# A change to a kernel

A Trainium2 kernel in raw Bass for eight cores. Each change is traced through the code before it is run; then its result is given, and at the end why.

## The inputs

From the reference program:

~~~python
kernel_name = 'mk_seq_postln_d1_jaxref_1024_1cb6d5'
def setup_inputs(seed: int = 0):
    np.random.seed(seed)
    _w = jnp.asarray
    def _L0_attn_setup():
        import jax, jax.numpy as jnp
        import numpy as np
        NUM_HEADS = 16
        key = jax.random.key(seed)
        kx, kq, kk, kv = jax.random.split(key, 4)
        N, S, D = (2, 4096, 1024)
        scale = 1.0 / np.sqrt(D)
        x = jax.random.normal(kx, (N, S, D), dtype=jnp.float32)
        Wq = jax.random.normal(kq, (D, D), dtype=jnp.float32) * scale
        Wk = jax.random.normal(kk, (D, D), dtype=jnp.float32) * scale
        Wv = jax.random.normal(kv, (D, D), dtype=jnp.float32) * scale
        return {'x': x, 'Wq': Wq, 'Wk': Wk, 'Wv': Wv}
    _L0_attn_in = _L0_attn_setup()
    def _L0_ffn_setup():
        import jax, jax.numpy as jnp
        import numpy as np
        HIDDEN = 1024
        NUM_EXPERTS = 16
        TOP_K = 6
        EPS = 1e-10
        key = jax.random.key(seed)
        k1, k2, k3, k4 = jax.random.split(key, 4)
        tokens = jax.random.normal(k1, (4, 2048, HIDDEN), dtype=jnp.float32)
        bound = 1.0 / np.sqrt(HIDDEN)
        router_w = jax.random.uniform(k2, (NUM_EXPERTS, HIDDEN), jnp.float32, -bound, bound)
        router_b = jax.random.uniform(k3, (NUM_EXPERTS,), jnp.float32, -bound, bound)
        expert_w = jax.random.normal(k4, (NUM_EXPERTS, HIDDEN, HIDDEN), dtype=jnp.float32) / np.sqrt(HIDDEN)
        return {'tokens': tokens, 'router_w': router_w, 'router_b': router_b, 'expert_w': expert_w}
    _L0_ffn_in = _L0_ffn_setup()
    _d = {
        "L0_attn_x": _L0_attn_in["x"],
        "L0_attn_Wq": _L0_attn_in["Wq"],
        "L0_attn_Wk": _L0_attn_in["Wk"],
        "L0_attn_Wv": _L0_attn_in["Wv"],
        "L0_ffn_router_w": _L0_ffn_in["router_w"],
        "L0_ffn_router_b": _L0_ffn_in["router_b"],
        "L0_ffn_expert_w": _L0_ffn_in["expert_w"],
    }
    _x0 = _d["L0_attn_x"]
    _d["L0_attn_x"] = jax.random.normal(jax.random.fold_in(jax.random.key(seed), 1), (4, 4096, 1024), dtype=_x0.dtype)
    del _x0
    return _d
~~~

## The kernel

This version passes the check below.

~~~python
import numpy as np
import ml_dtypes
import concourse.bass as bass
import concourse.mybir as mybir
from concourse.bass_utils import run_bass_kernel_spmd
dt = mybir.dt
AF = mybir.ActivationFunctionType
ALU = mybir.AluOpType
AX = mybir.AxisListType
BF16 = ml_dtypes.bfloat16
D = 1024
SQ = 4096
TOK = 2048
NE = 16
CH = 8
NPAIR = 8
NSEC = SQ // 512
NKC = SQ // 128
NQB = TOK // 256
NT = TOK // 128
WPB = NKC // 2
LEAD = 3
NWIN = NPAIR * NQB * WPB
EPS_LN = 1e-5
EPS_MOE = 1e-10
ABSENT = 256.0
SLOTS = 64
NPE = NE // 2
NU = NPE * NT
VW = 66
RING = 6
class Line:
    def __init__(self, sem):
        self.sem = sem
        self.n = 0
        self.fns = []
        self.passed = {}
    def do(self, fn):
        self.fns.append(fn)
    def tick(self, fn):
        self.n += 1
        self.fns.append(lambda e: fn(e).then_inc(self.sem, 1))
        return (self.sem, self.n)
    def wait(self, token):
        if token is None:
            return
        sem, v = token
        if self.passed.get(id(sem), 0) >= v:
            return
        self.passed[id(sem)] = v
        self.fns.append(lambda e: e.wait_ge(sem, v))
def build():
    nc = bass.Bass("TRN2", target_bir_lowering=False)
    d_xs = nc.dram_tensor("xs", [NSEC, 128, 4096], dt.float32, kind="ExternalInput").ap()
    d_xtm = nc.dram_tensor("xtm", [TOK, D], dt.float32, kind="ExternalInput").ap()
    d_wp = nc.dram_tensor("wp", [NPAIR, 128, 3072], dt.float32, kind="ExternalInput").ap()
    d_rw = nc.dram_tensor("rw", [128, CH * NE], dt.float32, kind="ExternalInput").ap()
    d_rb = nc.dram_tensor("rb", [128, 2 * NE], dt.float32, kind="ExternalInput").ap()
    d_ew = nc.dram_tensor("ew", [NE, 128, CH * D], dt.float32, kind="ExternalInput").ap()
    d_cb = nc.dram_tensor("cb", [128, 384], dt.bfloat16, kind="ExternalInput").ap()
    d_ci = nc.dram_tensor("ci", [128, 144], dt.float32, kind="ExternalInput").ap()
    d_y = nc.dram_tensor("y", [TOK, D], dt.float32, kind="ExternalOutput").ap()
    cms = []
    def alloc(name, shape, dtype, psum=False):
        cm = nc.psum_tensor(name, shape, dtype) if psum else nc.sbuf_tensor(name, shape, dtype)
        cms.append(cm)
        return cm.__enter__()
    def mksem(name):
        cm = nc.semaphore(name)
        cms.append(cm)
        return cm.__enter__()
    CB = alloc("s_CB", [128, 384], dt.bfloat16)
    CI = alloc("s_CI", [128, 144], dt.float32)
    idb, before, ones = CB[:, 0:128], CB[:, 128:256], CB[:, 256:384]
    rwb = alloc("s_rwb", [128, CH * NE], dt.bfloat16)
    rb2 = alloc("s_rb2", [128, 2 * NE], dt.float32)
    XT = alloc("s_XT", [128, NSEC * 4096], dt.bfloat16)
    ACC = alloc("s_ACC", [128, NT * D], dt.float32)
    KV = alloc("s_KV", [128, 2 * (SQ + NKC * 2 * VW + TOK)], dt.bfloat16)
    WP = alloc("s_WP", [128, 2 * 3072], dt.bfloat16)
    PR = alloc("s_PR", [128, RING * 1024], dt.bfloat16)
    X1B = alloc("s_X1B", [128, 2 * D], dt.bfloat16)
    OB = alloc("s_OB", [128, 264], dt.float32)
    TMP = alloc("s_TMP", [128, 256], dt.float32)
    RZ = alloc("s_RZ", [128, 4], dt.float32)
    GT = alloc("s_GT", [128, NT * NE], dt.float32)
    RK = alloc("s_RK", [128, NT * NE], dt.float32)
    CNT = alloc("s_CNT", [1, NT * NE], dt.float32)
    G3 = alloc("s_G3", [128, NT * NE * 3], dt.bfloat16)
    SB = alloc("s_SB", [128, 2 * NE], dt.bfloat16)
    GR = alloc("s_GR", [128, 2 * NE], dt.float32)
    GS = alloc("s_GS", [128, 4], dt.float32)
    OGS = alloc("s_OGS", [128, 1], dt.float32)
    FLG = alloc("s_FLG", [1, 2 * NPE], dt.int32)
    EP2 = alloc("s_EP2", [128, NT], dt.float32)
    ST = alloc("s_ST", [128, 12], dt.float32)
    MV = alloc("s_MV", [128, NT * 2], dt.float32)
    LV = alloc("s_LV", [128, NT], dt.float32)
    RS = alloc("s_RS", [128, NT], dt.float32)
    LG = alloc("s_LG", [128, 32], dt.float32)
    EX = alloc("s_EX", [128, 32], dt.float32)
    SL = alloc("s_SL", [128, 32], dt.float32)
    M8 = alloc("s_M8", [128, 16], dt.float32)
    SM = alloc("s_SM", [128, 20], dt.float32)
    PS = alloc("s_PS", [128, 4096], dt.float32, psum=True)
    def bank(i, w=512):
        return PS[:, i * 512: i * 512 + w]
    def kt_buf(c):
        return KV[:, (c % 2) * SQ: (c % 2 + 1) * SQ]
    VOFF = 2 * SQ
    VSZ = NKC * 2 * VW
    def v_buf(c):
        return KV[:, VOFF + (c % 2) * VSZ: VOFF + (c % 2 + 1) * VSZ]
    QOFF = VOFF + 2 * VSZ
    def q_buf(c):
        return KV[:, QOFF + (c % 2) * TOK: QOFF + (c % 2 + 1) * TOK]
    def w_buf(c, m):
        o = (c % 2) * 3072 + m * 1024
        return WP[:, o: o + 1024]
    def xsec(s):
        return XT[:, s * 4096: (s + 1) * 4096]
    def acc(t, lo=0, hi=D):
        return ACC[:, t * D + lo: t * D + hi]
    EWB = [XT[:, 16384:24576], XT[:, 24576:32768], KV[:, 0:8192], KV[:, 8192:16384]]
    gC = mksem("gC")
    gK = mksem("gK")
    gX = [mksem(f"gX{s}") for s in range(NSEC)]
    gW = [mksem("gW0"), mksem("gW1")]
    gE = [mksem(f"gE{i}") for i in range(4)]
    yA = [mksem(f"yA{i}") for i in range(NQB)]
    yO = mksem("yO")
    T = Line(mksem("tS"))
    V = Line(mksem("vS"))
    S = Line(mksem("sS"))
    G = Line(mksem("pS"))
    Y = Line(mksem("yS"))
    def load(line, dst, src, sem):
        line.do(lambda e: e.dma_start(out=dst, in_=src).then_inc(sem, 16))
    def vdrain():
        V.do(lambda v: v.drain())
    w_tok = {}
    x_tok = {}
    def load_w(c, gate=None):
        G.wait(gate)
        load(G, WP[:, (c % 2) * 3072: (c % 2 + 1) * 3072], d_wp[c], gW[c % 2])
        for m in range(3):
            w_tok[(c, m)] = (gW[c % 2], 16 * (c // 2 + 1))
    load(G, WP[:, 0:1024], d_wp[0][:, 0:1024], gK)
    w_tok[(0, 0)] = (gK, 16)
    for s in range(NSEC):
        load(G, xsec(s), d_xs[s], gX[s])
        x_tok[s] = (gX[s], 16)
        if s == 0:
            load(G, WP[:, 1024:3072], d_wp[0][:, 1024:3072], gW[0])
            w_tok[(0, 1)] = w_tok[(0, 2)] = (gW[0], 16)
    load_w(1)
    load(G, rwb[:, :], d_rw, gC)
    load(G, CB[:, :], d_cb, gC)
    load(G, CI[:, :], d_ci, gC)
    load(G, rb2[:, :], d_rb, gC)
    const_tok = (gC, 64)
    x0_tok = {}
    Y.wait(x_tok[NSEC - 2])
    for t in range(NT):
        load(Y, acc(t), d_xtm[t * 128:(t + 1) * 128, :], yA[t // 2])
        x0_tok[t // 2] = (yA[t // 2], 32)
    V.do(lambda v: v.memset(KV[:, VOFF:VOFF + 2 * VSZ], 1.0))
    vdrain()
    free = {b: [] for b in range(8)}
    fill_banks = [[7, 2, 3]]
    fu = [0]
    k_tok, q_tok, v_tok = {}, {}, {}
    unfinished = [False]
    def claim(b):
        for tok in free[b]:
            T.wait(tok)
    def fill_bank():
        b = fill_banks[0][fu[0] % len(fill_banks[0])]
        fu[0] += 1
        claim(b)
        return b
    def unit_kq(c, s, m):
        b = fill_bank()
        T.wait(w_tok[(c, m)])
        T.wait(x_tok[s])
        for dc in range(CH):
            def mm(t, dc=dc):
                return t.matmul(bank(b), w_buf(c, m)[:, dc * 128:(dc + 1) * 128],
                                xsec(s)[:, dc * 512:(dc + 1) * 512],
                                start=(dc == 0), stop=(dc == CH - 1))
            unfinished[0] = dc < CH - 1
            if dc < CH - 1:
                T.do(mm)
            else:
                done = T.tick(mm)
            if dc < CH - 1:
                yield 1
        V.wait(done)
        dst = (kt_buf(c) if m == 0 else q_buf(c))[:, s * 512:(s + 1) * 512]
        tok = V.tick(lambda v: v.tensor_copy(dst, bank(b)))
        free[b] = [tok]
        (k_tok if m == 0 else q_tok)[(c, s)] = tok
        yield 1
    def unit_v(c, s):
        b = fill_bank()
        T.wait(w_tok[(c, 2)])
        T.wait(x_tok[s])
        for tt in range(4):
            for dc in range(CH):
                def mm(t, dc=dc, tt=tt):
                    return t.matmul(
                        PS[:, b * 512 + tt * 128: b * 512 + (tt + 1) * 128],
                        xsec(s)[:, dc * 512 + tt * 128: dc * 512 + (tt + 1) * 128],
                        w_buf(c, 2)[:, dc * 128:(dc + 1) * 128],
                        start=(dc == 0), stop=(dc == CH - 1))
                if (tt, dc) != (3, CH - 1):
                    T.do(mm)
                else:
                    done = T.tick(mm)
                unfinished[0] = (tt, dc) != (3, CH - 1)
                if dc % 4 == 3 and unfinished[0]:
                    yield 1
        V.wait(done)
        dst = v_buf(c).rearrange("p (k h w) -> p k h w", h=2, w=VW)[:, s * 4:(s + 1) * 4, :, 0:64]
        src = bank(b).rearrange("p (k h w) -> p k h w", h=2, w=64)
        tok = V.tick(lambda v: v.tensor_copy(dst, src))
        free[b] = [tok]
        v_tok[(c, s)] = tok
        yield 1
    def run(unit):
        for _ in unit:
            pass
    act = {}
    pending = []
    def fill(steps):
        while steps > 0:
            if not pending:
                break
            if next(pending[0], None) is None:
                pending.pop(0)
                continue
            steps -= 1
            if not unfinished[0]:
                break
    def next_up(units):
        i = 1 if unfinished[0] else 0
        pending[i:i] = units
    def settle():
        while unfinished[0]:
            next(pending[0])
    def need(table, key):
        while key not in table:
            if next(pending[0], None) is None:
                pending.pop(0)
        return table[key]
    order = [(0, qb, 4 * s + 2 * k) for s in range(NSEC) for qb in range(LEAD) for k in range(2)]
    order += [(c, qb, 2 * w) for c in range(NPAIR) for qb in range(NQB) for w in range(WPB)
              if c > 0 or qb >= LEAD]
    NLEAD = LEAD * WPB
    def slot_of(n):
        return n % 2 if n < NLEAD + 2 else (n - NLEAD - 2) % 3
    def acc_bank(c, qb):
        return (6, 4, 5)[qb] if c == 0 and qb < LEAD else 6
    def scores(n):
        c, qb, kc = order[n]
        i = slot_of(n)
        claim(2 * i)
        claim(2 * i + 1)
        T.wait(need(k_tok, (c, kc // 4)))
        T.wait(need(q_tok, (c, qb // 2)))
        for k in range(2):
            for h in range(2):
                def mm(t, h=h, k=k):
                    rows = slice(h * 64, (h + 1) * 64)
                    o = (2 * i + h) * 512 + k * 256
                    return t.matmul(PS[:, o:o + 256],
                                    kt_buf(c)[rows, (kc + k) * 128:(kc + k + 1) * 128],
                                    q_buf(c)[rows, qb * 256:(qb + 1) * 256],
                                    start=True, stop=True, tile_position=(h * 64, 0))
                if (k, h) == (1, 1):
                    done = T.tick(mm)
                else:
                    T.do(mm)
        S.wait(done)
        act[n] = S.tick(lambda s: s.activation(
            PR[:, (n % RING) * 1024:(n % RING + 1) * 1024],
            PS[:, i * 1024:(i + 1) * 1024], AF.Exp, bias=-3.0, scale=0.125))
        free[2 * i] = free[2 * i + 1] = [act[n]]
    def values(n):
        c, qb, kc = order[n]
        T.wait(act[n])
        T.wait(need(v_tok, (c, kc // 4)))
        ab = acc_bank(c, qb)
        if kc == 0:
            claim(ab)
        for k in range(2):
            for h in range(2):
                for q in range(2):
                    def mm(t, h=h, q=q, k=k):
                        o = ab * 512 + (h * 2 + q) * VW
                        p = (n % RING) * 1024 + h * 512 + k * 256 + q * 128
                        v0 = ((kc + k) * 2 + h) * VW
                        return t.matmul(PS[:, o:o + 65], PR[:, p:p + 128],
                                        v_buf(c)[:, v0:v0 + 65],
                                        start=(kc + k == 0 and h == 0 and q == 0),
                                        stop=(kc + k == NKC - 1), skip_group_check=True)
                    if kc + k == NKC - 1 and h == 1 and q == 1:
                        epilogue(c, qb, T.tick(mm))
                    else:
                        T.do(mm)
    epi_tok = {}
    def epilogue(c, qb, done):
        ob = OB[:, :]
        vdrain()
        V.wait(done)
        ab = acc_bank(c, qb)
        tok = V.tick(lambda v: v.tensor_copy(
            ob.rearrange("p (g w) -> p g w", w=VW)[:, :, 0:65],
            bank(ab, 264).rearrange("p (g w) -> p g w", w=VW)[:, :, 0:65]))
        free[ab] = [tok]
        epi_tok[(c, qb)] = tok
        V.wait(x0_tok[qb])
        o = ob.rearrange("p (h q w) -> p h q w", h=2, w=VW)
        rz = RZ[:, :].rearrange("p (h q) -> p h q", h=2)
        tmp = TMP[:, :].rearrange("p (h q w) -> p h q w", h=2, w=64)
        a = ACC[:, qb * 2 * D:(qb + 1) * 2 * D].rearrange("p (q w) -> p q w", q=2)
        vdrain()
        V.do(lambda v: v.reciprocal(rz, o[:, :, :, 64]))
        vdrain()
        for h in range(2):
            V.do(lambda v, h=h: v.tensor_tensor(
                tmp[:, h], o[:, h, :, 0:64],
                rz[:, h].unsqueeze(2).to_broadcast([128, 2, 64]), ALU.mult))
        vdrain()
        for h in range(2):
            lo = (2 * c + h) * 64
            V.do(lambda v, h=h, lo=lo: v.tensor_tensor(
                a[:, :, lo:lo + 64], tmp[:, h], a[:, :, lo:lo + 64], ALU.add))
    x1_tok, x1t_tok, gate_tok, mv_tok, rs_tok = {}, {}, {}, {}, {}
    def mv(t, k):
        return MV[:, t * 2 + k: t * 2 + k + 1]
    def stats(t):
        vdrain()
        for k in range(2):
            V.do(lambda v, k=k: v.bn_stats(ST[:, k * 6:(k + 1) * 6], acc(t, k * 512, (k + 1) * 512)))
        vdrain()
        mv_tok[t] = V.tick(lambda v: v.bn_aggr(MV[:, t * 2: t * 2 + 2], ST[:, :]))
    def rstd(t, n):
        S.wait(mv_tok[t + n - 1])
        var = MV[:, t * 2:(t + n) * 2].rearrange("p (i k) -> p i k", k=2)[:, :, 1]
        S.do(lambda s: s.activation(LV[:, t:t + n], var, AF.Ln, bias=eps_ap[:, :], scale=1.0))
        S.do(lambda s: s.drain())
        tok = S.tick(lambda s: s.activation(RS[:, t:t + n], LV[:, t:t + n], AF.Exp,
                                            bias=0.0, scale=-0.5))
        for i in range(n):
            rs_tok[t + i] = tok
    eps_ap = alloc("s_eps", [128, 1], dt.float32)
    V.do(lambda v: v.memset(eps_ap[:, :], EPS_LN))
    def x1b(t):
        return XT[:, t * D:(t + 1) * D]
    def x1t(t):
        return X1B[:, (t % 2) * D:(t % 2 + 1) * D]
    def normal1(t):
        V.wait(rs_tok[t])
        V.do(lambda v: v.tensor_scalar(x1b(t), acc(t), mv(t, 0), RS[:, t:t + 1],
                                       ALU.subtract, ALU.mult))
        x1_tok[t] = V.tick(lambda v: v.tensor_scalar(acc(t), acc(t), mv(t, 0), RS[:, t:t + 1],
                                                     ALU.subtract, ALU.mult))
    def turn1(t, half):
        T.wait(x1_tok[t])
        T.wait(const_tok)
        b = fill_bank()
        for cc in range(4):
            def mm(t_, cc=cc):
                d0 = (half * 4 + cc) * 128
                return t_.matmul(PS[:, b * 512 + cc * 128: b * 512 + (cc + 1) * 128],
                                 x1b(t)[:, d0:d0 + 128], idb, start=True, stop=True)
            if cc < 3:
                T.do(mm)
            else:
                done = T.tick(mm)
        unfinished[0] = False
        V.wait(done)
        dst = x1t(t)[:, half * 512:(half + 1) * 512]
        x1t_tok[t] = V.tick(lambda v: v.tensor_copy(dst, bank(b)))
        free[b] = [x1t_tok[t]]
        yield 1
    lg_tok = {}
    ex_tok = {}
    later = {}
    step = [0]
    def at(m, fn):
        later.setdefault(m, []).append(fn)
    def logits(qb):
        b = fill_bank()
        T.wait(x1t_tok[qb * 2 + 1])
        for i in range(2):
            t = qb * 2 + i
            for dc in range(CH):
                def mm(t_, t=t, i=i, dc=dc):
                    return t_.matmul(PS[:, b * 512 + i * NE: b * 512 + (i + 1) * NE],
                                     x1t(t)[:, dc * 128:(dc + 1) * 128],
                                     rwb[:, dc * NE:(dc + 1) * NE],
                                     start=(dc == 0), stop=(dc == CH - 1))
                if (i, dc) != (1, CH - 1):
                    T.do(mm)
                else:
                    done = T.tick(mm)
        V.wait(done)
        V.wait(const_tok)
        V.wait(ex_tok[qb - 1] if qb else None)
        assert qb == 0 or qb - 1 in gate_tok
        free[b] = [V.tick(lambda v: v.tensor_tensor(LG[:, :], bank(b, 2 * NE), rb2[:, :], ALU.add))]
        l3 = LG[:, :].rearrange("p (i e) -> p i e", i=2)
        vdrain()
        V.do(lambda v: v.reduce_max(SM[:, 0:2], l3, axis=AX.X))
        vdrain()
        lg_tok[qb] = V.tick(lambda v: v.tensor_tensor(
            l3, l3, SM[:, 0:2].unsqueeze(2).to_broadcast([128, 2, NE]), ALU.subtract))
        pieces = gating(qb)
        at(step[0] + 2, lambda: router_exp(qb))
        for k in range(4):
            at(step[0] + 3 + k, lambda: next(pieces))
        at(step[0] + 7, lambda: next_up([ranks(qb)]))
        yield 1
    def router_exp(qb):
        S.wait(lg_tok[qb])
        ex_tok[qb] = S.tick(lambda s: s.activation(EX[:, :], LG[:, :], AF.Exp, bias=0.0, scale=1.0))
    def gating(qb):
        V.wait(ex_tok[qb])
        e3 = EX[:, :].rearrange("p (i e) -> p i e", i=2)
        s3 = SL[:, :].rearrange("p (i e) -> p i e", i=2)
        m3 = M8[:, :].rearrange("p (i k) -> p i k", i=2)
        def sm(k):
            return SM[:, k * 2:(k + 1) * 2]
        def wide(ap):
            return ap.unsqueeze(2).to_broadcast([128, 2, NE])
        V.do(lambda v: v.reduce_sum(sm(1), e3, axis=AX.X))
        for i in range(2):
            V.do(lambda v, i=i: v.max(M8[:, i * 8:(i + 1) * 8], EX[:, i * NE:(i + 1) * NE]))
        vdrain()
        yield
        V.do(lambda v: v.reciprocal(sm(2), sm(1)))
        V.do(lambda v: v.reduce_sum(sm(3), m3[:, :, 0:6], axis=AX.X))
        V.do(lambda v: v.tensor_tensor(s3, e3, m3[:, :, 5:6].to_broadcast([128, 2, NE]), ALU.is_ge))
        vdrain()
        V.do(lambda v: v.tensor_tensor(sm(4), sm(3), sm(2), ALU.mult))
        vdrain()
        V.do(lambda v: v.tensor_scalar(sm(5), sm(4), EPS_MOE, None, ALU.add))
        vdrain()
        V.do(lambda v: v.reciprocal(sm(6), sm(5)))
        vdrain()
        V.do(lambda v: v.tensor_tensor(sm(7), sm(4), sm(6), ALU.mult))
        V.do(lambda v: v.tensor_tensor(sm(8), sm(2), sm(6), ALU.mult))
        vdrain()
        yield
        V.do(lambda v: v.tensor_scalar(EP2[:, qb * 2:(qb + 1) * 2], sm(7), EPS_MOE, None, ALU.mult))
        V.do(lambda v: v.tensor_scalar(sm(9), sm(7), EPS_MOE, None, ALU.max))
        vdrain()
        V.do(lambda v: v.reciprocal(sm(1), sm(9)))
        vdrain()
        V.do(lambda v: v.tensor_tensor(sm(3), sm(8), sm(1), ALU.mult))
        vdrain()
        V.do(lambda v: v.tensor_tensor(e3, e3, wide(sm(3)), ALU.mult))
        vdrain()
        g3 = GT[:, qb * 32:(qb + 1) * 32].rearrange("p (i e) -> p i e", i=2)
        V.do(lambda v: v.tensor_tensor(g3, s3, e3, ALU.mult))
        V.do(lambda v: v.tensor_copy(SB[:, :], SL[:, :]))
        yield
        vdrain()
        g = GT[:, qb * 32:(qb + 1) * 32]
        parts = G3[:, qb * 96:(qb + 1) * 96].rearrange("p (e k) -> p e k", k=3)
        V.do(lambda v: v.tensor_copy(parts[:, :, 0], g))
        vdrain()
        V.do(lambda v: v.tensor_tensor(GR[:, :], g, parts[:, :, 0], ALU.subtract))
        vdrain()
        V.do(lambda v: v.tensor_copy(parts[:, :, 1], GR[:, :]))
        vdrain()
        V.do(lambda v: v.tensor_tensor(GR[:, :], GR[:, :], parts[:, :, 1], ALU.subtract))
        vdrain()
        gate_tok[qb] = V.tick(lambda v: v.tensor_copy(parts[:, :, 2], GR[:, :]))
        vdrain()
        yield
    rank_tok = {}
    def ranks(qb):
        T.wait(gate_tok[qb])
        b = fill_bank()
        T.do(lambda t: t.matmul(bank(b, 32), before, SB[:, :], start=True, stop=True))
        done = T.tick(lambda t: t.matmul(PS[:, b * 512 + 32:b * 512 + 64], ones, SB[:, :],
                                         start=True, stop=True))
        unfinished[0] = False
        V.wait(done)
        V.do(lambda v: v.scalar_tensor_tensor(RK[:, qb * 32:(qb + 1) * 32], SL[:, :], -ABSENT,
                                              bank(b, 32), ALU.mult, ALU.add))
        rank_tok[qb] = V.tick(lambda v: v.tensor_copy(
            CNT[:, qb * 32:(qb + 1) * 32], PS[0:1, b * 512 + 32:b * 512 + 64]))
        free[b] = [rank_tok[qb]]
        vdrain()
        if qb == NQB - 1:
            at(step[0] + 2, flags)
        yield 1
    e_tok, eps_tok = {}, {}
    p_tok, pt_tok, gs_tok, xs_tok, e_end, hi_tok, lo_tok, sc_tok = ({} for _ in range(8))
    YB, GB, OB2, MB = (0, 1, 2), 4, (3, 6), 7
    def load_e(e, gates=()):
        for gate in gates:
            G.wait(gate)
        load(G, EWB[e % 4], d_ew[e], gE[e % 4])
        e_tok[e] = (gE[e % 4], 16 * (e // 4 + 1))
    def put(u):
        return WP[:, 4096 + (u % 3) * 128: 4096 + (u % 3 + 1) * 128]
    def xs(u):
        return WP[:, (u % 3) * 1024:(u % 3 + 1) * 1024]
    def pts(u):
        return PR[:, 4096 + (u % 4) * 128: 4096 + (u % 4 + 1) * 128]
    def hi(u):
        return PR[:, (u % 2) * 1024:(u % 2 + 1) * 1024]
    def lo(u):
        return PR[:, 2048 + (u % 2) * 1024: 2048 + (u % 2 + 1) * 1024]
    OXS, OPUT, OPT = WP[:, 3072:4096], WP[:, 4480:4608], PR[:, 4608:4736]
    OX, OG3 = WP[:, 4608:5632], WP[:, 5632:5638]
    def put_op(v, dst, rank, first):
        return v.tensor_tensor(
            dst.rearrange("p (i s) -> p i s", i=2),
            CI[:, first:first + SLOTS].unsqueeze(1).to_broadcast([128, 2, SLOTS]),
            rank.unsqueeze(2).to_broadcast([128, 2, SLOTS]),
            ALU.is_equal)
    def turn_mms(gates, m):
        o = MB * 512
        mms = []
        for i in range(2):
            c = slice(i * 64, (i + 1) * 64)
            mms.append(lambda t_, c=c, i=i: t_.matmul(
                PS[c, o:o + 128], m[:, c], idb, start=True, stop=True, tile_position=(0, i * 64)))
        for i in range(2):
            c = slice(i * 64, (i + 1) * 64)
            mms.append(lambda t_, c=c, i=i: t_.matmul(
                PS[c, o + 128:o + 131], m[:, c], gates[:, i * 3:(i + 1) * 3], start=True, stop=True,
                tile_position=(0, i * 64)))
        return mms
    def gather_mms(x, m):
        mms = []
        for dc in range(CH):
            for i in range(2):
                def mm(t_, dc=dc, i=i):
                    o = GB * 512 + dc * 128
                    return t_.matmul(PS[i * 64:(i + 1) * 64, o:o + 128],
                                     x[:, dc * 128 + i * 64: dc * 128 + (i + 1) * 64], m,
                                     start=True, stop=True, tile_position=(0, i * 64))
                mms.append(mm)
        return mms
    def expert_mms(p, jh, b, x):
        mms = []
        for dc in range(CH):
            for i in range(2):
                def mm(t_, dc=dc, i=i):
                    w = EWB[(2 * p + i) % 4]
                    return t_.matmul(PS[i * 64:(i + 1) * 64, b * 512:(b + 1) * 512],
                                     x[:, dc * 128 + i * 64: dc * 128 + (i + 1) * 64],
                                     w[:, dc * D + jh * 512: dc * D + (jh + 1) * 512],
                                     start=(dc == 0), stop=(dc == CH - 1),
                                     tile_position=(0, i * 64))
                mms.append(mm)
        return mms
    def back_mms(jh, m, high, low):
        mms = []
        for k, y in enumerate((high, low)):
            for i in range(2):
                def mm(t_, k=k, y=y, i=i):
                    return t_.matmul(PS[i * 64:(i + 1) * 64, OB2[jh] * 512:(OB2[jh] + 1) * 512],
                                     m[:, i * 64:(i + 1) * 64], y[:, jh * 512:(jh + 1) * 512],
                                     start=(k == 0), stop=(k == 1), tile_position=(0, i * 64))
                mms.append(mm)
        return mms
    def all_mms(mms):
        for mm in mms[:-1]:
            T.do(mm)
        return T.tick(mms[-1])
    seq = ([(0, t) for t in range(12)] + [(1, t) for t in range(8)]
           + [(0, t) for t in range(12, NT)] + [(1, t) for t in range(8, NT)]
           + [(p, t) for p in range(2, NPE) for t in range(NT)])
    def place(u):
        p, t = seq[u]
        V.wait(rank_tok[t // 2])
        V.wait(const_tok)
        V.wait(xs_tok.get(u - 3))
        p_tok[u] = V.tick(lambda v: put_op(
            v, put(u), RK[:, t * NE + 2 * p: t * NE + 2 * p + 2], 0))
    def gather(u):
        p, t = seq[u]
        T.wait(p_tok[u])
        T.wait(const_tok)
        claim(MB)
        done = all_mms(turn_mms(G3[:, (t * NE + 2 * p) * 3:(t * NE + 2 * p + 2) * 3], put(u)))
        S.wait(done)
        S.wait(sc_tok.get((u - 4, 1)))
        pt_tok[u] = S.tick(lambda s: s.activation(pts(u), bank(MB, 128), AF.Copy, bias=0.0, scale=1.0))
        V.wait(pt_tok[u])
        V.wait(hi_tok.get((u - 4, 1)))
        gs_tok[u] = V.tick(lambda v: v.reduce_sum(
            GS[:, u % 4:u % 4 + 1], PS[:, MB * 512 + 128: MB * 512 + 131], axis=AX.X))
        free[MB] = [gs_tok[u]]
        claim(GB)
        claim(GB + 1)
        done = all_mms(gather_mms(x1b(t), put(u)))
        S.wait(done)
        S.wait(e_end.get(u - 3))
        xs_tok[u] = S.tick(lambda s: s.activation(xs(u), PS[:, GB * 512: GB * 512 + 1024], AF.Copy,
                                                  bias=0.0, scale=1.0))
        free[GB] = free[GB + 1] = [xs_tok[u]]
    def run_expert(u):
        p, t = seq[u]
        T.wait(xs_tok[u])
        T.wait(e_tok[2 * p])
        T.wait(e_tok[2 * p + 1])
        for jh in range(2):
            b = YB[(2 * u + jh) % 3]
            h = slice(jh * 512, (jh + 1) * 512)
            claim(b)
            done = e_end[u] = all_mms(expert_mms(p, jh, b, xs(u)))
            S.wait(done)
            S.wait(gs_tok[u])
            S.wait(sc_tok.get((u - 2, 1)))
            hi_tok[(u, jh)] = S.tick(lambda s, h=h, b=b: s.activation(
                hi(u)[:, h], bank(b), AF.Copy, bias=0.0, scale=GS[:, u % 4:u % 4 + 1]))
            V.wait(hi_tok[(u, jh)])
            V.wait(sc_tok.get((u - 2, 1)))
            lo_tok[(u, jh)] = V.tick(lambda v, h=h, b=b: v.scalar_tensor_tensor(
                lo(u)[:, h], bank(b), GS[:, u % 4:u % 4 + 1], hi(u)[:, h], ALU.mult, ALU.subtract))
            free[b] = [lo_tok[(u, jh)]]
    def put_back(u):
        p, t = seq[u]
        T.wait(pt_tok[u])
        for jh in range(2):
            T.wait(lo_tok[(u, jh)])
            claim(OB2[jh])
            sc_tok[(u, jh)] = all_mms(back_mms(jh, pts(u), hi(u), lo(u)))
            V.wait(sc_tok[(u, jh)])
            V.wait(eps_tok.get(t))
            a = acc(t, jh * 512, (jh + 1) * 512)
            tok = V.tick(lambda v, a=a, jh=jh: v.tensor_tensor(a, bank(OB2[jh]), a, ALU.add))
            free[OB2[jh]] = [tok]
        if p == 0:
            S.wait(tok)
            eps_tok[t] = S.tick(lambda s: s.activation(acc(t), acc(t), AF.Identity,
                                                       bias=EP2[:, t:t + 1], scale=1.0))
    flag_tok = []
    def flags():
        cnt = CNT[:, :].rearrange("o (t p i) -> o p t i", t=NT, i=2)
        def row(ap):
            return ap.rearrange("o (p t) -> o p t", t=NT)
        mx, over, bits = TMP[0:1, 0:NU], OB[0:1, 0:NU], OB[0:1, NU:2 * NU]
        V.do(lambda v: v.tensor_reduce(row(mx), cnt, axis=AX.X, op=ALU.max))
        vdrain()
        V.do(lambda v: v.tensor_scalar(over, mx, SLOTS + 0.5, None, ALU.is_gt))
        vdrain()
        V.do(lambda v: v.reduce_sum(EX[0:1, 0:NPE], row(over), axis=AX.X))
        V.do(lambda v: v.tensor_tensor(
            row(bits), row(over), CI[0:1, 128:128 + NT].unsqueeze(1).to_broadcast([1, NPE, NT]),
            ALU.mult))
        vdrain()
        V.do(lambda v: v.reduce_sum(EX[0:1, NPE:2 * NPE], row(bits), axis=AX.X))
        vdrain()
        flag_tok.append(V.tick(lambda v: v.tensor_copy(FLG[:, :], EX[0:1, 0:2 * NPE])))
    oT, oV, oS, oE, oP, oA = (mksem(n) for n in ("oT", "oV", "oS", "oE", "oP", "oA"))
    many_reg, tile_reg = {}, []
    def spill(p, u):
        h0, l0 = hi(u + 1), lo(u + 1)
        weights = [e_tok[2 * p], e_tok[2 * p + 1]]
        banks_free = [tok for b in range(8) for tok in free[b]]
        back = sc_tok[(u - 1, 1)]
        for line in (T, V, S):
            line.wait(flag_tok[0])
        def many(e):
            if id(e) not in many_reg:
                many_reg[id(e)] = e.alloc_register(f"many{len(many_reg)}")
            e.reg_load(many_reg[id(e)], FLG[0:1, p:p + 1])
            return many_reg[id(e)]
        def tensor(e):
            n = many(e)
            with e.If_ne(n, 0):
                for sem, v in banks_free + weights:
                    e.wait_ge(sem, v)
                with e.Fori(0, n):
                    e.wait_ge(oV, 1)
                    for mm in turn_mms(OG3, OPUT) + gather_mms(OX, OPUT):
                        ins = mm(e)
                    ins.then_inc(oT, 1)
                    e.wait_ge(oS, 1)
                    for mm in expert_mms(p, 0, YB[0], OXS) + expert_mms(p, 1, YB[1], OXS):
                        ins = mm(e)
                    ins.then_inc(oT, 1)
                    e.wait_ge(oV, 3)
                    for mm in back_mms(0, OPT, h0, l0) + back_mms(1, OPT, h0, l0):
                        ins = mm(e)
                    ins.then_inc(oT, 1)
                    e.wait_ge(oV, 4)
                    e.sem_inc(oE, 1)
                    e.wait_ge(oP, 1)
                    e.sem_clear(oP)
        def vector(e):
            n = many(e)
            with e.If_ne(n, 0):
                e.drain()
                if not tile_reg:
                    tile_reg.extend([e.alloc_register("tiles"), e.alloc_register("tile")])
                e.reg_load(tile_reg[0], FLG[0:1, NPE + p:NPE + p + 1])
                for t in range(NT):
                    e.reg_alu(tile_reg[1], tile_reg[0], 1 << t, ALU.bitwise_and)
                    with e.If_ne(tile_reg[1], 0):
                        one_tile(e, t)
        def one_tile(e, t):
            e.tensor_copy(OX, x1b(t))
            e.tensor_copy(OG3, G3[:, (t * NE + 2 * p) * 3:(t * NE + 2 * p + 2) * 3])
            put_op(e, OPUT, RK[:, t * NE + 2 * p: t * NE + 2 * p + 2], SLOTS).then_inc(oV, 1)
            e.wait_ge(oS, 1)
            e.reduce_sum(OGS[:, :], PS[:, MB * 512 + 128: MB * 512 + 131],
                         axis=AX.X).then_inc(oV, 1)
            e.wait_ge(oS, 2)
            for jh in range(2):
                h = slice(jh * 512, (jh + 1) * 512)
                ins = e.scalar_tensor_tensor(l0[:, h], bank(YB[jh]), OGS[:, :], h0[:, h],
                                             ALU.mult, ALU.subtract)
            ins.then_inc(oV, 1)
            e.wait_ge(oT, 3)
            for jh in range(2):
                a = acc(t, jh * 512, (jh + 1) * 512)
                ins = e.tensor_tensor(a, bank(OB2[jh]), a, ALU.add)
            ins.then_inc(oV, 1)
            e.wait_ge(oE, 2)
            for sem in (oT, oV, oS, oE):
                e.sem_clear(sem)
            e.sem_inc(oP, 1)
            e.sem_inc(oA, 1)
        def scalar(e):
            n = many(e)
            with e.If_ne(n, 0):
                e.wait_ge(*back)
                with e.Fori(0, n):
                    e.wait_ge(oT, 1)
                    e.activation(OPT, bank(MB, 128), AF.Copy, bias=0.0, scale=1.0)
                    e.activation(OXS, PS[:, GB * 512: GB * 512 + 1024], AF.Copy, bias=0.0,
                                 scale=1.0).then_inc(oS, 1)
                    e.wait_ge(oT, 2)
                    e.wait_ge(oV, 2)
                    for jh in range(2):
                        h = slice(jh * 512, (jh + 1) * 512)
                        ins = e.activation(h0[:, h], bank(YB[jh]), AF.Copy, bias=0.0,
                                           scale=OGS[:, :])
                    ins.then_inc(oS, 1)
                    e.wait_ge(oV, 4)
                    e.sem_inc(oE, 1)
                    e.wait_ge(oA, 1)
                    e.sem_clear(oA)
        T.do(tensor)
        V.do(vector)
        S.do(scalar)
    def normal2(t):
        line = G if t < NT - 2 else V
        line.wait(rs_tok[t])
        Y.wait(line.tick(lambda e: e.tensor_scalar(acc(t), acc(t), mv(t, 0), RS[:, t:t + 1],
                                                   ALU.subtract, ALU.mult)))
        load(Y, d_y[t * 128:(t + 1) * 128, :], acc(t), yO)
    def proj_units(c):
        return [u for s in range(NSEC) for u in
                ([unit_kq(c, s, 0), unit_v(c, s)] + ([unit_kq(c, s, 1)] if s < NQB // 2 else []))]
    per_pair = NQB * WPB
    last0 = (NPAIR - 1) * per_pair
    for qb in range(NQB):
        base = (last0 + (qb + 1) * WPB) // 2 + 2
        for i in range(2):
            t = qb * 2 + i
            at(base + i, lambda t=t: stats(t))
            at(base + 4 + i, lambda t=t: normal1(t))
        at(base + 3, lambda qb=qb: rstd(qb * 2, 2))
        at(base + 7, lambda qb=qb: pending.extend(
            [turn1(qb * 2 + i, half) for i in range(2) for half in range(2)] + [logits(qb)]))
    pending.extend([unit_kq(0, 0, 0), unit_kq(0, 0, 1), unit_v(0, 0), unit_kq(0, 1, 0),
                    unit_v(0, 1), unit_kq(0, 1, 1)])
    pending.extend(u for s in range(2, NSEC) for u in (unit_kq(0, s, 0), unit_v(0, s)))
    pending.extend(unit_kq(0, s, 1) for s in range(2, NQB // 2))
    for _ in range(3):
        run(pending.pop(0))
    fill_banks[0] = [7]
    todo = []
    for m in range(NWIN // 2):
        step[0] = m
        n = 2 * m
        c = n // per_pair
        r = n % per_pair
        if n == NLEAD:
            pending.extend(proj_units(1))
        if r == 4 and 0 < c < NPAIR - 1:
            pending.extend(proj_units(c + 1))
        for k in range(2):
            scores(n + k)
            todo.append(n + k)
        ended = False
        while todo and todo[0] <= n - 2:
            c_, qb_, kc_ = order[todo[0]]
            if ended and kc_ == 0:
                break
            ended = kc_ == NKC - 2
            values(todo.pop(0))
        fill(8 if n < NLEAD else 4 if c == 0 else 3)
        if m == NWIN // 2 - 4:
            for u in range(3):
                place(u)
        for fn in later.pop(m, []):
            fn()
        if r == per_pair // 2 and c + 2 < NPAIR:
            assert (c, NSEC - 1) in v_tok and (c, NQB // 2 - 1) in q_tok
            load_w(c + 2, (T.sem, T.n))
        if n == last0 - 2:
            while pending:
                run(pending.pop(0))
            load_e(0, [(T.sem, T.n)])
            load_e(1)
    gather(0)
    while todo:
        values(todo.pop(0))
    att_end = (T.sem, T.n)
    load_e(2, [att_end])
    load_e(3)
    settle()
    gather(1)
    at_end = {p: max(u for u in range(NU) if seq[u][0] == p) for p in range(NPE)}
    for u in range(NU):
        p, t = seq[u]
        run_expert(u)
        if u + 2 < NU:
            gather(u + 2)
        if u + 3 < NU:
            place(u + 3)
        if p == NPE - 1 and t > 1:
            stats(t - 2)
        if u > 0:
            put_back(u - 1)
        if p == NPE - 1 and t > 2:
            rstd(t - 3, 1)
            normal2(t - 3)
        for k in range(2):
            step[0] = NWIN // 2 + 2 * u + k
            for fn in later.pop(step[0], []):
                fn()
        if pending:
            run(pending.pop(0))
        if u == at_end[p] and p < NPE - 1:
            spill(p, u)
            if p == NPE - 2:
                spill(p + 1, u)
        for q in range(NPE - 2):
            if u == at_end[q] + 1:
                for i in range(2):
                    load_e(2 * q + 4 + i, [e_end[u]])
    put_back(NU - 1)
    for t in (NT - 3, NT - 2, NT - 1):
        if t > NT - 3:
            stats(t)
        rstd(t, 1)
        normal2(t)
    Y.wait((yO, 16 * NT))
    G.wait((yO, 16 * NT))
    with nc.Block() as block:
        @block.sync
        def _(e):
            for fn in Y.fns:
                fn(e)
        @block.gpsimd
        def _(e):
            for fn in G.fns:
                fn(e)
        @block.tensor
        def _(e):
            for fn in T.fns:
                fn(e)
        @block.vector
        def _(e):
            for fn in V.fns:
                fn(e)
        @block.scalar
        def _(e):
            for fn in S.fns:
                fn(e)
    for cm in cms[::-1]:
        cm.__exit__(None, None, None)
    return nc
_NC = None
def kernel(L0_attn_x, L0_attn_Wq, L0_attn_Wk, L0_attn_Wv,
           L0_ffn_router_w, L0_ffn_router_b, L0_ffn_expert_w):
    global _NC
    x = np.ascontiguousarray(np.asarray(L0_attn_x, dtype=np.float32))
    def by_pair(w):
        wt = np.asarray(w, np.float32).T.reshape(CH, 128, NPAIR, 128)
        return wt.transpose(2, 1, 0, 3)
    wp = np.ascontiguousarray(np.stack(
        [by_pair(L0_attn_Wk), by_pair(L0_attn_Wq), by_pair(L0_attn_Wv)], axis=2
    ).reshape(NPAIR, 128, 3072))
    rw = np.ascontiguousarray(np.asarray(L0_ffn_router_w, np.float32).T.reshape(
        CH, 128, NE).transpose(1, 0, 2).reshape(128, CH * NE))
    rb = np.ascontiguousarray(np.broadcast_to(
        np.tile(np.asarray(L0_ffn_router_b, np.float32), 2), (128, 2 * NE)))
    ew = np.ascontiguousarray(np.asarray(L0_ffn_expert_w, np.float32).reshape(
        NE, CH, 128, D).transpose(0, 2, 1, 3).reshape(NE, 128, CH * D))
    cb = np.concatenate([np.eye(128), np.triu(np.ones((128, 128)), 1), np.ones((128, 128))],
                        axis=1).astype(BF16)
    ci = np.ascontiguousarray(np.broadcast_to(np.concatenate(
        [np.arange(128) - ABSENT, 2.0 ** np.arange(NT)]).astype(np.float32), (128, 144)))
    in_maps = []
    for core in range(8):
        n, h = core // 2, core % 2
        own = x[n, h * TOK:(h + 1) * TOK]
        other = x[n, (1 - h) * TOK:(2 - h) * TOK]
        xa = np.concatenate([own, other], axis=0).reshape(NSEC, 512, CH, 128)
        in_maps.append({
            "xs": np.ascontiguousarray(xa.transpose(0, 3, 2, 1).reshape(NSEC, 128, 4096)),
            "xtm": np.ascontiguousarray(own),
            "wp": wp, "rw": rw, "rb": rb, "ew": ew, "cb": cb, "ci": ci,
        })
    if _NC is None:
        _NC = build()
    res = run_bass_kernel_spmd(_NC, in_maps, core_ids=list(range(8)))
    out = np.concatenate([r["y"] for r in res.results], axis=0)
    return out.reshape(4, SQ, D)
~~~

## The check

Each version is built for the chip and then run in the instruction-level simulator with its race detector on. The run must end, and the outputs must be finite and agree with the reference within bounds. A version can fail by a data race, a semaphore race, a deadlock, NaN or inf, wrong values, a read of memory that it has not written, or a refusal by the build. The simulator fills memory that was never written with NaN and refuses most reads of bytes that still belong to an earlier tile.

## Change 1, to the kernel above

~~~diff
--- before.py
+++ after.py
@@ -662,71 +662,98 @@
         V.do(lambda v: v.reduce_sum(EX[0:1, NPE:2 * NPE], row(bits), axis=AX.X))
         vdrain()
         flag_tok.append(V.tick(lambda v: v.tensor_copy(FLG[:, :], EX[0:1, 0:2 * NPE])))
-    oT, oV, oS, oE, oP, oA = (mksem(n) for n in ("oT", "oV", "oS", "oE", "oP", "oA"))
-    many_reg, tile_reg = {}, []
+    oT, oV, oS, oG, oC, oE, oP, oA = (
+        mksem(n) for n in ("oT", "oV", "oS", "oG", "oC", "oE", "oP", "oA"))
+    V.do(lambda v: v.sem_inc(oP, 1))
+    V.do(lambda v: v.sem_inc(oA, 1))
+    many_reg, tile_reg = {}, {}
     def spill(p, u):
         h0, l0 = hi(u + 1), lo(u + 1)
-        weights = [e_tok[2 * p], e_tok[2 * p + 1]]
-        banks_free = [tok for b in range(8) for tok in free[b]]
+        latest = {}
+        for sem, v in ([tok for b in range(8) for tok in free[b]] + [e_tok[2 * p], e_tok[2 * p + 1]]):
+            latest[id(sem)] = (sem, max(v, latest.get(id(sem), (sem, 0))[1]))
+        ready = list(latest.values())
         back = sc_tok[(u - 1, 1)]
-        for line in (T, V, S):
+        for line in (T, V, S, G):
             line.wait(flag_tok[0])
         def many(e):
             if id(e) not in many_reg:
                 many_reg[id(e)] = e.alloc_register(f"many{len(many_reg)}")
             e.reg_load(many_reg[id(e)], FLG[0:1, p:p + 1])
             return many_reg[id(e)]
+        def tiles(e, work):
+            if id(e) not in tile_reg:
+                k = len(tile_reg)
+                tile_reg[id(e)] = (e.alloc_register(f"tiles{k}"), e.alloc_register(f"tile{k}"))
+            word, part = tile_reg[id(e)]
+            e.reg_load(word, FLG[0:1, NPE + p:NPE + p + 1])
+            def among(t0, t1):
+                e.reg_alu(part, word, (1 << t1) - (1 << t0), ALU.bitwise_and)
+                with e.If_ne(part, 0):
+                    if t1 - t0 == 1:
+                        work(e, t0)
+                    else:
+                        among(t0, (t0 + t1) // 2)
+                        among((t0 + t1) // 2, t1)
+            among(0, NT // 2)
+            among(NT // 2, NT)
+        def gpsimd(e):
+            n = many(e)
+            with e.If_ne(n, 0):
+                tiles(e, take_tile)
+        def take_tile(e, t):
+            e.tensor_copy(OX, x1b(t))
+            e.tensor_copy(OG3, G3[:, (t * NE + 2 * p) * 3:(t * NE + 2 * p + 2) * 3])
+            for i in range(2):
+                col = t * NE + 2 * p + i
+                ins = e.tensor_scalar(OPUT[:, i * SLOTS:(i + 1) * SLOTS], CI[:, SLOTS:2 * SLOTS],
+                                      RK[:, col:col + 1], None, ALU.is_equal)
+            ins.then_inc(oG, 1)
+            e.wait_ge(oC, 1)
+            e.sem_clear(oC)
         def tensor(e):
             n = many(e)
             with e.If_ne(n, 0):
-                for sem, v in banks_free + weights:
+                for sem, v in ready:
                     e.wait_ge(sem, v)
                 with e.Fori(0, n):
-                    e.wait_ge(oV, 1)
-                    for mm in turn_mms(OG3, OPUT) + gather_mms(OX, OPUT):
+                    e.wait_ge(oP, 1)
+                    e.sem_clear(oP)
+                    e.wait_ge(oG, 1)
+                    e.sem_clear(oG)
+                    for mm in gather_mms(OX, OPUT) + turn_mms(OG3, OPUT):
                         ins = mm(e)
                     ins.then_inc(oT, 1)
                     e.wait_ge(oS, 1)
-                    for mm in expert_mms(p, 0, YB[0], OXS) + expert_mms(p, 1, YB[1], OXS):
-                        ins = mm(e)
-                    ins.then_inc(oT, 1)
-                    e.wait_ge(oV, 3)
-                    for mm in back_mms(0, OPT, h0, l0) + back_mms(1, OPT, h0, l0):
-                        ins = mm(e)
-                    ins.then_inc(oT, 1)
-                    e.wait_ge(oV, 4)
+                    e.sem_inc(oC, 1)
+                    for jh in range(2):
+                        for mm in expert_mms(p, jh, YB[jh], OXS):
+                            ins = mm(e)
+                        ins.then_inc(oT, 1)
+                    for jh in range(2):
+                        e.wait_ge(oV, 2 + jh)
+                        for mm in back_mms(jh, OPT, h0, l0):
+                            ins = mm(e)
+                        ins.then_inc(oT, 1)
                     e.sem_inc(oE, 1)
-                    e.wait_ge(oP, 1)
-                    e.sem_clear(oP)
         def vector(e):
             n = many(e)
             with e.If_ne(n, 0):
-                e.drain()
-                if not tile_reg:
-                    tile_reg.extend([e.alloc_register("tiles"), e.alloc_register("tile")])
-                e.reg_load(tile_reg[0], FLG[0:1, NPE + p:NPE + p + 1])
-                for t in range(NT):
-                    e.reg_alu(tile_reg[1], tile_reg[0], 1 << t, ALU.bitwise_and)
-                    with e.If_ne(tile_reg[1], 0):
-                        one_tile(e, t)
+                tiles(e, one_tile)
         def one_tile(e, t):
-            e.tensor_copy(OX, x1b(t))
-            e.tensor_copy(OG3, G3[:, (t * NE + 2 * p) * 3:(t * NE + 2 * p + 2) * 3])
-            put_op(e, OPUT, RK[:, t * NE + 2 * p: t * NE + 2 * p + 2], SLOTS).then_inc(oV, 1)
-            e.wait_ge(oS, 1)
+            e.wait_ge(oT, 1)
             e.reduce_sum(OGS[:, :], PS[:, MB * 512 + 128: MB * 512 + 131],
                          axis=AX.X).then_inc(oV, 1)
-            e.wait_ge(oS, 2)
             for jh in range(2):
+                e.wait_ge(oS, 2 + jh)
                 h = slice(jh * 512, (jh + 1) * 512)
-                ins = e.scalar_tensor_tensor(l0[:, h], bank(YB[jh]), OGS[:, :], h0[:, h],
-                                             ALU.mult, ALU.subtract)
-            ins.then_inc(oV, 1)
-            e.wait_ge(oT, 3)
+                e.scalar_tensor_tensor(l0[:, h], bank(YB[jh]), OGS[:, :], h0[:, h],
+                                       ALU.mult, ALU.subtract).then_inc(oV, 1)
             for jh in range(2):
+                e.wait_ge(oT, 4 + jh)
                 a = acc(t, jh * 512, (jh + 1) * 512)
-                ins = e.tensor_tensor(a, bank(OB2[jh]), a, ALU.add)
-            ins.then_inc(oV, 1)
+                e.tensor_tensor(a, bank(OB2[jh]), a, ALU.add)
+            e.drain()
             e.wait_ge(oE, 2)
             for sem in (oT, oV, oS, oE):
                 e.sem_clear(sem)
@@ -737,24 +764,26 @@
             with e.If_ne(n, 0):
                 e.wait_ge(*back)
                 with e.Fori(0, n):
-                    e.wait_ge(oT, 1)
-                    e.activation(OPT, bank(MB, 128), AF.Copy, bias=0.0, scale=1.0)
-                    e.activation(OXS, PS[:, GB * 512: GB * 512 + 1024], AF.Copy, bias=0.0,
-                                 scale=1.0).then_inc(oS, 1)
-                    e.wait_ge(oT, 2)
-                    e.wait_ge(oV, 2)
-                    for jh in range(2):
-                        h = slice(jh * 512, (jh + 1) * 512)
-                        ins = e.activation(h0[:, h], bank(YB[jh]), AF.Copy, bias=0.0,
-                                           scale=OGS[:, :])
-                    ins.then_inc(oS, 1)
-                    e.wait_ge(oV, 4)
-                    e.sem_inc(oE, 1)
+                    e.activation(LG[0:1, 0:1], EX[0:1, 0:1], AF.Copy, bias=0.0, scale=1.0)
                     e.wait_ge(oA, 1)
                     e.sem_clear(oA)
+                    e.wait_ge(oT, 1)
+                    e.activation(OXS, PS[:, GB * 512: GB * 512 + 1024], AF.Copy, bias=0.0, scale=1.0)
+                    e.activation(OPT, bank(MB, 128), AF.Copy, bias=0.0, scale=1.0).then_inc(oS, 1)
+                    e.wait_ge(oV, 1)
+                    for jh in range(2):
+                        e.wait_ge(oT, 2 + jh)
+                        h = slice(jh * 512, (jh + 1) * 512)
+                        e.activation(h0[:, h], bank(YB[jh]), AF.Copy, bias=0.0,
+                                     scale=OGS[:, :]).then_inc(oS, 1)
+                    e.sem_inc(oE, 1)
+        G.do(gpsimd)
         T.do(tensor)
         V.do(vector)
         S.do(scalar)
+        added = V.tick(lambda v: v.drain())
+        for b in OB2:
+            free[b] = free[b] + [added]
     def normal2(t):
         line = G if t < NT - 2 else V
         line.wait(rs_tok[t])
~~~

### Trace

1. Hunks in order.
 - Semaphores `oG`, `oC` are added. `oP` and `oA` are raised once on Vector. `tile_reg` becomes one register pair per engine.
 - `ready` merges the bank and weight tokens. The GpSimd line `G` also waits for `flag_tok[0]`.
 - `tiles`/`among` search the tile mask by halves.
 - `take_tile` on GpSimd now writes `OX`, `OG3`, `OPUT` (WP 4480 to 5638).
 - `tensor` issues gathers before turns, ticks `oT` five times, and takes `oP`, `oG` at the loop top.
 - `one_tile` loses its three setup writes and the opening drain. It waits on `oT` 1, `oS` 2 and 3, and `oT` 4 and 5.
 - `scalar` copies banks 4 and 5 first, then bank 7, and starts each trip with a one-element copy into `LG`.
 - `added` joins `free[3]` and `free[6]`.

2. Do the two tile walks agree with the loop count? Take mask 0x8004. `among(0, 8)` ANDs 255 and gives 4, then descends to t=2. `among(8, 16)` ANDs 65280 and descends to t=15. `part` is overwritten inside a branch, but each sibling recomputes it from `word`, which stays intact. GpSimd and Vector both visit 2 then 15, and `n` is 2 for the `Fori` loops. An empty mask has n=0 on every engine. The walks agree.

3. Are the GpSimd operands legal and written? All are SBUF. `RK[:, col:col+1]` is fp32 [128,1], and `CI[:, 64:128]` holds slot numbers shifted by 64, as `put_op(..., SLOTS)` used. `x1b`, `G3`, `RK` and `FLG` were written by Vector before the flag tick, and `CI` was awaited by Vector before it. `G` waits on that tick. The old projection weights in WP were last read by matmuls that the rank chain follows. No GpSimd instruction here reads what another GpSimd instruction of the same tile wrote, so the stale read between Q7 cores cannot arise.

4. Run `oG` and `oC` by hand.
 - Tile 1: GpSimd raises `oG` to 1. Tensor waits and clears it, issues its matmuls, sees `oS>=1`, and raises `oC`. GpSimd waits and clears it.
 - Tile 2: `oG` rises only after that `oC`, so after Tensor's clear. Tensor raises `oC` again only after the second `oG`, so after GpSimd's clear.
 - Last tile: both end at 0, ready for the next spill.
 - `OX`, `OG3` and `OPUT` are overwritten only after `oC`, which follows `oS` 1, which follows `oT` 1 on the final turn matmul. Matmuls complete in program order, so all reads are over.

5. Run `oT`, `oV`, `oS`.
 - `oT`: turns 1, experts 2 and 3, back matmuls 4 and 5.
 - `oV`: reduce 1, low halves 2 and 3.
 - `oS`: bank 7 copy 1, high halves 2 and 3.
 - Vector sees `oT` 5 and `oS` 3. Tensor sees `oV` 3 before its `oE`, and Scalar sees `oV` 1 and `oT` 3 before its own. At `oE` 2 nobody still waits on the cleared semaphores, and every increment has landed.

6. `oP` and `oA` start at 1 through Vector, ordered by the flag. The first trip takes each to 0, Vector's tile end puts 1 back, the next trip takes it, and the last tile leaves 1 for the next spill. Vector raises them only after `oE` 2, which follows both clears. No cycle appears: Tensor needs `oG`, which needs only the flag or the previous `oC`; its weights for pair 7 were queued on `G` at `at_end[5] + 1`, before this spill.

7. Tensor now leaves the loop without awaiting the final adds. Could `put_back` overwrite banks 3 and 6? `added` is a Vector tick after them, and `claim(OB2[jh])` waits for it. Banks 0 and 1 are covered by `oV` 3, banks 4 and 5 by `oS` 1, and bank 7 by `oV` and `oS`. All reuse in Tensor order is guarded.

8. Scalar also leaves early. Its next write to `hi(u + 1)` waits on `e_end[u + 1]`, a later matmul than the spill's back matmuls, so those reads are done. In the double spill at `NPE - 2`, the second one waits on `oA`. In a further spill tile `l0` is rewritten only after the next `oT` 1, which is likewise behind the back matmuls.

9. Does dropping `e.drain()` expose `acc(t)` or `OGS`? The last adds before the spill are in `free[3]` and `free[6]`. Tensor awaits those through `ready`, and Vector hears back through `oT`. Pair 0's `eps` write to tile 14 precedes Scalar's `oS` increments on the same FIFO engine. `OGS` is read by Vector after `oS` 2, which followed `oV` 1. The reads are safe. The small `LG` copy reads `EX` written before the flag, and `LG` has no remaining reader.

10. Which engines touch bank 7 after `oT` 1? Vector has `e.wait_ge(oT, 1)` and then `e.reduce_sum(OGS..., PS[:, MB*512+128 : MB*512+131])`. Scalar has `e.wait_ge(oT, 1)`, the copy of banks 4 and 5, then `e.activation(OPT, bank(MB, 128), ...)`. Is there an edge between the two bank 7 reads? The activation's `oS` 1 is awaited only by Tensor. Vector's `oV` 1 is awaited by Scalar after that activation has been issued. Neither read waits for the other. The removed `e.wait_ge(oS, 1)` was the edge, and the ordinary path still has `V.wait(pt_tok[u])`.

11. Do two reads matter? The Trainium skill's page on PSUM, Partial Sum Buffer, says VectorE and ScalarE accesses to one bank and quadrant must not coincide, reads against reads included, even at disjoint columns. Both reads span 128 partitions. The 1024-column copy, near a microsecond, usually lets the three-column reduce finish first, but Vector may arrive late from earlier work or its branch search, so timing is not an order.

12. Is the branch reached? A tile has 128 tokens, 6 of 16 experts each: mean 48, deviation about 5.5. More than 64 is three deviations, and eight cores hold 2048 tile and expert pairs, so a few overflows are likely.

13. Weighing: the counters, buffer reuse and arithmetic hold. The one open place is the unordered pair of bank 7 reads by Scalar and Vector. The forecast is a PSUM bank conflict there. The doubt is whether the detector reports read against read when their times happen not to overlap.

Verdict before the run: it fails with a data race (chance of passing: 45 in 100).

### Result

The version failed with a data race.

~~~text
PsumBankConflict: PSUM bank conflict (core 0): Activation READ(s_PS) and the earlier DVE READ(s_PS) both use PSUM bank 7, partitions 0-31, and nothing orders them: the earlier instruction is DVE instruction #1180 and engine Activation is only synchronized with DVE instructions through #1179.
Prior Instruction I-31293 : DVE TensorReduce out=[dt.float32@s_OGS_set:[[1, 128], [1, 1]]] in=[dt.float32@s_PS_set+3712:[[4096, 128], [1, 3]]] op=AluOpType.add axis=AxisListType.X  update:S[oV]++1
Current Instruction I-37171 : ACT Activation out=[dt.bfloat16@s_PR_set+4608:[[6144, 128], [1, 128]]] in=[dt.float32@s_PS_set+3584:[[4096, 128], [1, 128]], 0, 1, 0] func=ActivationFunctionType.Copy  update:S[oS]++1
~~~

## Trying a fix

Step 10 found this fault. The DVE TensorReduce with `update:S[oV]++1` is the read of columns 3712 on. The ACT Activation with `update:S[oS]++1` is the `OPT` copy from 3584. DVE #1180 is one past #1179, so Activation lacks that reduce's `oV` 1. Moving the existing `e.wait_ge(oV, 1)` ahead of the copy supplies it.

~~~diff
--- before.py
+++ after.py
@@ -770,6 +770,6 @@
                     e.wait_ge(oT, 1)
                     e.activation(OXS, PS[:, GB * 512: GB * 512 + 1024], AF.Copy, bias=0.0, scale=1.0)
+                    e.wait_ge(oV, 1)
                     e.activation(OPT, bank(MB, 128), AF.Copy, bias=0.0, scale=1.0).then_inc(oS, 1)
-                    e.wait_ge(oV, 1)
                     for jh in range(2):
                         e.wait_ge(oT, 2 + jh)
~~~

Scalar reads bank 7 only after Vector's reduce has completed. Vector needs only `oT` 1 for that reduce, so the moved wait closes no cycle, and every count stays the same. `OGS` is still awaited before its use as a scale. Banks 0 and 1 already pass from Scalar to Vector through `oS` 2 and 3. The remaining risk is a second fault in the new handshakes or early loop exits that this conflict hid. Chance of passing: 84 in 100.

The patched version passed the check.

The pass confirms that the moved wait orders the two bank 7 reads and that no second fault showed in the simulator; the patched version was not run on a chip. The patch cures the fault. It gives up the freedom of the `OPT` copy to run beside the reduce, and `oS` 1, with the expert matmuls and `oC` behind it, now follows the reduce. A wait for `oS` 1 before `reduce_sum` in `one_tile` would be another place to mend.

## Why change 1 failed

The deciding rule is on the Trainium skill's page "PSUM — Partial Sum Buffer": two engines must not touch one bank and quadrant together, reads included, even at disjoint columns. Before the change, `e.wait_ge(oS, 1)` stood ahead of `reduce_sum`, and `oS` rose with the `OXS` activation issued after the `OPT` one. The change released `reduce_sum` and the `OPT` activation by the same `oT` 1, with no wait between the two.

On a chip an overlap raises `PSUM_COLLISION` and mostly returns wrong data. The long Scalar copy may separate the two reads in time, but nothing guarantees it.

The trace in hindsight. Step 10 decided it, with the rule for reads against reads from step 11. Step 1 has a slip: the opening `e.drain()` was removed from `vector`, not from `one_tile`. The result settles two doubts: the overflow branch of step 12 is taken on core 0, and the detector reports an unordered pair of reads, the doubt left in step 13. The patched version keeps every other part of the change, so the counters and early exits closed in steps 4 to 9 drew no report in the simulator.

To carry over. When a change moves a consumer's wait to an earlier semaphore, list every engine that the same count releases and check whether two of them touch one PSUM bank and quadrant with nothing ordering the two accesses, reads and disjoint columns included.
